# A change to a kernel

A Trainium2 kernel in raw Bass. Each change is traced through the code before it is run; then its result is given, and at the end why.

## The inputs

From the reference program:

~~~python
kernel_name = 'mk_adj_resnorm_d4_adj_r2_406b77'
~~~

The reference program's inputs, by name, type and shape:

~~~text
x: float32 [128, 128, 256]
adj: float32 [128, 128, 128]
nodemask: bool [128, 128]
L0_gnn_W_qkv: float32 [256, 1536]
L0_gnn_W_out: float32 [512, 256]
L0_gnn_b_out: float32 [256]
L1_gnn_W: float32 [256, 512]
L2_gnn_Wv: float32 [256, 256]
L2_gnn_bv: float32 [256]
L2_gnn_aw: float32 [512, 1]
L2_gnn_ab: float32 [1]
L2_gnn_Wk: float32 [3, 256, 256]
L2_gnn_bk: float32 [3, 256]
L3_gnn_W: float32 [256, 256]
L3_gnn_a: float32 [512, 1]
~~~

## The kernel

This version passes the check below. Parts that the changes do not touch are left out, as marked.

~~~python
from contextlib import ExitStack
import concourse.bass as bass
from concourse import mybir
F32 = mybir.dt.float32
BF16 = mybir.dt.bfloat16
F16 = mybir.dt.float16
U8 = mybir.dt.uint8
ALU = mybir.AluOpType
ACT = mybir.ActivationFunctionType
AX = mybir.AxisListType
B = 128
N = 128
D = 256
KT = D // 128
HEADS = 8
DH = 64
INNER = HEADS * DH
PAIRS = HEADS // 2
UH = 4
SCALE = DH**-0.5
# ... lines 21 to 23 left out
HEADROOM = 2.0**-10
TINY = 1e-30
BANK = 512
def wait(eng, sem, count):
    if not isinstance(count, int) or count > 0:
        eng.wait_ge(sem, count)
class Chain:
    def __init__(self, eng, sem, per=0, missing=0):
        self.eng, self.sem, self.per, self.missing, self.n, self.at = eng, sem, per, missing, 0, 0
    def begin(self, step):
        first = isinstance(step, int) and step == 0
        self.at, self.n = (0 if first else step * self.per - self.missing), 0
    def mark(self, ins):
        ins.then_inc(self.sem, 1)
        self.n += 1
        return self.at + self.n
    def settle(self, count):
        self.eng.wait_ge(self.sem, count)
    def link(self, ins):
        self.settle(self.mark(ins))
    def end(self, step):
        first = isinstance(step, int) and step == 0
# ... lines 46 to 52 left out
def program(nc, x, adj, adj_t, nodemask, w_qkv, w_out, b_out, w1_t, wv, bv, aw, ab, wk, bk, w3, a3, out):
    with ExitStack() as top:
# ... lines 55 to 59 left out
        layer0(nc, x_res, ident, consts, x, adj, nodemask, w_qkv, w_out, b_out)
# ... lines 61 to 63 left out
def tools(nc, tag):
    ctx = ExitStack()
    def sb(name, shape, dt=F32):
        return ctx.enter_context(nc.sbuf_tensor(f"{tag}_{name}", shape, dt))
    def bank(name):
        return ctx.enter_context(nc.psum_tensor(f"{tag}_ps_{name}", [128, BANK], F32))
    return ctx, sb, bank
def layer0(nc, x_res, ident, consts, x, adj, nodemask, w_qkv, w_out, b_out):
    minus_half, minus_one = consts
    GROUPS = B // 2
    UNITS = 2 * B
    ctx, sb, bank = tools(nc, "a")
# ... lines 76 to 81 stand in the diff
        mask_u8 = sb("mask_u8", [B, N], U8)
        mask_f = sb("mask_f", [B, N])
        neg_bf = sb("neg_bf", [B, N], BF16)
        row_lambda = sb("row_lambda", [N, B])
        row_uniform = sb("row_uniform", [N, B])
        x_in = [sb(f"x_in{p}", [N, 2, D]) for p in range(2)]
        xb = [sb(f"xb{p}", [N, 2, D]) for p in range(2)]
        adj_in = [sb(f"adj_in{p}", [N, 2, N]) for p in range(2)]
# ... lines 90 to 93 left out
        xT_hi = sb("xT_hi", [128, KT, 2 * N], F16)
        xT_lo = sb("xT_lo", [128, KT, 2 * N], F16)
# ... lines 96 to 104 left out
        kT = [sb(f"kT{p}", [128, PAIRS, 2, 2, N]) for p in range(2)]
        v_sb = [sb(f"v{p}", [N, 2, INNER]) for p in range(2)]
# ... lines 107 to 119 left out
        ps_out = [bank(f"out{i}") for i in range(2)]
        ps_proj = [bank(f"proj{i}") for i in range(2)]
        sem = lambda name: ctx.enter_context(nc.semaphore(f"a_{name}"))
        w_loaded, zeroed, sel_made, mask_made, mask_turned, tables = map(sem, "w_loaded zeroed sel_made mask_made mask_turned tables".split())
        x_loaded = [sem(f"x_loaded{p}") for p in range(2)]
        adj_loaded = [sem(f"adj_loaded{p}") for p in range(2)]
        proj_done, projA, projD = map(sem, "proj_done projA projD".split())
        scores, max_done, exp_done, attn, turned, turned_sb = map(sem, "scores max_done exp_done attn turned turned_sb".split())
# ... lines 128 to 139 stand in the diff
            return not isinstance(t, int) or 2 * t + r < GROUPS
        def copied(eng, m, chunk):
            who, k = COPY[chunk]
            wait(eng, projA if who == "A" else projD, PER[who] * m + k)
        block = nc.Block()
# ... lines 145 to 163 stand in the diff
                steps(sp, GROUPS // 2, load)
            @block.gpsimd
            def _(pool):
                nc.gpsimd.memset(ident[:], 0.0).then_inc(zeroed, 1)
                nc.gpsimd.memset(minus_one[:], -1.0)
                nc.gpsimd.memset(headroom[:], HEADROOM).then_inc(zeroed, 1)
                nc.gpsimd.memset(minus_half[:], -0.5).then_inc(zeroed, 1)
                pool.wait_ge(zeroed, 3)
                nc.gpsimd.affine_select(out=ident[:], in_=ident[:], compare_op=ALU.not_equal, fill=1.0, base=0,
                                        pattern=[[-1, 128]], channel_multiplier=1).then_inc(sel_made, 1)
                def add_bias(t, r):
# ... lines 175 to 181 stand in the diff
                    m, p, k = group(t, r)
                    pool.wait_ge(adj_loaded[p], 32 * (k + 1))
                    pool.wait_ge(e_done, m + 1)
                    wait(pool, attn, 4 * (m - 1))
                    steps_of_gate = [(e_adj[:], adj_in[p][:], ALU.add), (gate[p][:], mrow[:], ALU.mult)]
                    if isinstance(m, int) and m == 0:
                        pool.wait_ge(tables, 1)
                    for table, op in ((row_lambda, ALU.mult), (row_uniform, ALU.add)):
                        steps_of_gate.append((gate[p][:], table[:, bass.ds(2 * m, 2)].unsqueeze(2).to_broadcast([N, 2, N]), op))
                    for i, (in0, in1, op) in enumerate(steps_of_gate):
                        last = nc.gpsimd.tensor_tensor(gate[p][:], in0, in1, op)
                        if i < 3:
                            pool.drain()
                    last.then_inc(gate_done, 1)
                def rstd_of(g, p):
                    wait(pool, var_done, g + 1)
                    nc.gpsimd.tensor_tensor(rstd[p][:], veps[p][:], minus_half[:], ALU.pow).then_inc(rstd_done, 1)
                def spread(t, r):
                    pool.wait_ge(x_most_done, 2 * t + r + 1)
# ... lines 201 to 209 stand in the diff
                def body(t):
                    for p in range(2):
                        m = 2 * t + p
                        if there(t, p + 1):
                            prepare(t, p + 1)
                        if there(t, p + 2):
                            spread(t, p + 2)
                        if there(t, p + 1):
                            add_bias(t, p + 1)
                        if not isinstance(t, int) or m > 0:
# ... lines 220 to 224 left out
            def _(act):
                def copy_chunk(t, r, chunk):
# ... lines 227 to 229 left out
                    if chunk == X:
                        act.wait_ge(scale_done, m + 1)
                        nc.scalar.mul(xT_hi[:].rearrange("p k n -> p (k n)"), src[:], x_inv[:]).then_inc(projA, 1)
                        return
                    if chunk == KB:
                        pairs = src[:].rearrange("p (c g n) -> p c g n", c=2, g=2)
                        nc.scalar.mul(kT[p][0:64, 2:4, :, 0, :], pairs[0:64], back[p][0:64, :])
                        nc.scalar.mul(kT[p][64:128, 2:4, :, 1, :], pairs[64:128], back[p][64:128, :]).then_inc(projA, 1)
                        return
                    if chunk in (QA, QB):
                        c = 0 if chunk == QA else 2
                        dst, scale = qT[p][:, c:c + 2, :].rearrange("p c n -> p (c n)"), back_q[p]
                    else:
                        dst, scale = v_sb[p][:, chunk - V0, :], back[p]
                    nc.scalar.mul(dst, src[:], scale[:]).then_inc(projA, 1)
                def exp_adj(t, r):
                    m, p, k = group(t, r)
                    act.wait_ge(adj_loaded[p], 32 * (k + 1))
                    wait(act, gate_done, m)
                    nc.scalar.copy(mrow[:], mrow_in[p][:])
                    nc.scalar.activation(e_adj[:], adj_in[p][:], ACT.Exp, scale=-1.0).then_inc(e_done, 1)
                def exp_scores(u, p):
                    act.wait_ge(max_done, u + 1)
                    for h in range(UH):
# ... lines 254 to 259 stand in the diff
                exp_scores(0, 0)
                copy_chunk(0, 1, X)
                copy_chunk(0, 1, QA)
                def body(t):
                    for r in range(2):
                        for u in range(4):
                            unit = 8 * t + 4 * r + u
                            if not isinstance(unit, int) or unit + 1 < UNITS:
# ... lines 268 to 271 left out
                            if early[1] != KA and there(t, r + early[0]):
                                copy_chunk(t, r + early[0], early[1])
                            if u == 0 and there(t, r + 1):
                                exp_adj(t, r + 1)
                            act.wait_ge(ctx_done, unit + 1)
                            nc.scalar.copy(ctxT[64:128, :, :], ps_ctx[64:128, :].rearrange("p (c h n) -> p c h n", c=2, h=2)[:, :, 1, :]).then_inc(ctx_hi, 1)
                            if late and there(t, r + late[0]):
                                copy_chunk(t, r + late[0], late[1])
                steps(act, GROUPS // 2, body)
# ... lines 281 to 300 stand in the diff
                    dve.wait_ge(x_loaded[p], 16 * (k + 1))
                    nc.vector.tensor_reduce(x_most[:], x_in[p][:], op=ALU.max, axis=AX.XY, apply_absolute_value=True).then_inc(x_most_done, 1)
                def scale_of(t, r):
                    m, p, _ = group(t, r)
                    dve.wait_ge(x_spread, m + 1)
                    chain.link(nc.vector.tensor_scalar(x_scale[:], x_max[:], TINY, None, ALU.max))
                    nc.vector.reciprocal(x_inv[:], x_scale[:])
                    nc.vector.tensor_scalar(back_q[p][:], x_scale[:], w.scale[:], SCALE, ALU.mult, ALU.mult)
                    nc.vector.tensor_scalar(back[p][:], x_scale[:], w.scale[:], None, ALU.mult).then_inc(scale_done, 1)
                def copy_x_lo(t, r):
# ... lines 311 to 313 left out
                    nc.vector.scalar_tensor_tensor(out=xT_lo[:].rearrange(flat), in0=ps_proj[(r + X) % 2][:], scalar=x_inv[:],
                                                   in1=xT_hi[:].rearrange(flat), op0=ALU.mult, op1=ALU.subtract).then_inc(projD, 1)
                def copy_ka(t, r):
                    m, p, _ = group(t, r)
                    dve.wait_ge(proj_done, 7 * m + KA + 1)
                    src = ps_proj[(r + KA) % 2][:].rearrange("p (c g n) -> p c g n", c=2, g=2)
                    nc.vector.tensor_scalar(kT[p][0:64, 0:2, :, 0, :], src[0:64], back[p][0:64, :], None, ALU.mult)
                    nc.vector.tensor_scalar(kT[p][64:128, 0:2, :, 1, :], src[64:128], back[p][64:128, :], None, ALU.mult).then_inc(projD, 1)
                def maximum(u, p):
                    dve.wait_ge(scores, u + 1)
                    nc.vector.tensor_reduce(negmax[p][:], ps_score[p][:].rearrange("p (h n) -> p h n", h=UH), op=ALU.max, axis=AX.X,
                                            negate=True).then_inc(max_done, 1)
                def inverse(u, p):
                    dve.wait_ge(exp_done, u + 1)
                    return chain.mark(nc.vector.reciprocal(rinv[:], rowsum[p][:]))
                def factor(g, found):
                    chain.settle(found)
                    return chain.mark(nc.vector.tensor_scalar(rinv[:], rinv[:], row_lambda[:, bass.ds(g, 1)], None, ALU.mult))
                def weigh(p, gp, gg, found):
                    chain.settle(found)
                    for h in range(UH):
                        last = nc.vector.scalar_tensor_tensor(out=prob[p][:, h, :], in0=prob[p][:, h, :], scalar=rinv[:, h:h + 1],
                                                              in1=gate[gp][:, gg, :], op0=ALU.mult, op1=ALU.add)
                    last.then_inc(attn, 1)
                def residual(g, p, gg):
                    dve.wait_ge(out_done, g + 1)
                    nc.vector.tensor_tensor(y[gg][:], ps_out[gg][:, 0:D], xb[p][:, gg, :], ALU.add).then_inc(res_done, 1)
                    dve.wait_ge(res_done, g + 1)
                    nc.vector.bn_stats(stats[:], y[gg][:])
                    dve.drain()
                    chain.link(nc.vector.bn_aggr(mv[gg][:], stats[:]))
                    nc.vector.tensor_scalar(veps[gg][:], mv[gg][:, 1:2], LN_EPS, None, ALU.add).then_inc(var_done, 1)
                def norm(g, gg):
                    dve.wait_ge(rstd_done, g + 1)
                    nc.vector.tensor_scalar(x_res[:, bass.ds(g, 1), :].rearrange("p a d -> p (a d)"), y[gg][:], mv[gg][:, 0:1], rstd[gg][:],
# ... lines 349 to 357 stand in the diff
                dve.wait_ge(gate_done, 1)
                weigh(0, 0, 0, found)
                maximum(1, 1)
                scale_of(0, 1)
                copy_x_lo(0, 1)
                prologue = chain.n
                chain.per, chain.missing = 8 * 2 + 4 + 2, 1
                def body(t):
                    chain.begin(t)
                    chain.at = chain.at + prologue
                    for r in range(2):
                        n = 2 * t + r
                        for u in range(4):
                            unit = 4 * n + u
                            early = BESIDE[u][0]
                            more = not isinstance(t, int) or unit + 1 < UNITS
                            before = not isinstance(t, int) or n > 0
                            if more:
                                found = inverse(unit + 1, (u + 1) % 2)
# ... lines 377 to 387 left out
                            if not isinstance(t, int) or unit + 2 < UNITS:
# ... lines 389 to 391 left out
                            if u == 0:
                                if there(t, r + 1):
                                    copy_ka(t, r + 1)
                                if there(t, r + 2):
                                    magnitude(t, r + 2)
                            if u == 1:
                                if there(t, r + 2):
                                    scale_of(t, r + 2)
                                else:
                                    chain.link(nc.vector.memset(x_scale[:], 0.0))
# ... lines 402 to 407 left out
                    if not (isinstance(t, int) and t > 0):
# ... lines 409 to 414 left out
            def _(pe):
# ... lines 416 to 418 left out
                def chunk(t, r, c):
# ... lines 420 to 426 left out
                    if c == X:
                        pe.wait_ge(x_loaded[p], 16 * (k + 1))
                        for kt in range(KT):
                            for g in range(2):
                                last = nc.tensor.transpose(dst[:, (2 * kt + g) * N:(2 * kt + g + 1) * N],
                                                           x_in[p][:, g, kt * 128:(kt + 1) * 128], ident[:])
                    elif c in (V0, V1):
                        last = split_product(nc, dst[:], [[v[:, kt, (c - V0) * N:(c - V0 + 1) * N] for kt in range(KT)] for v in (xT_hi, xT_lo)],
                                             [[v[:, kt, 2 * INNER:3 * INNER] for kt in range(KT)] for v in (w.hi, w.lo)])
                    else:
                        if c == QA:
                            copied(pe, m, X)
                        first = (0 if c in (QA, QB) else INNER) + (0 if c in (QA, KA) else 2 * 128)
                        for i in range(2):
                            columns = slice(first + i * 128, first + (i + 1) * 128)
                            last = split_product(nc, dst[:, i * 2 * N:(i + 1) * 2 * N],
                                                 [[v[:, kt, columns] for kt in range(KT)] for v in (w.hi, w.lo)],
                                                 [[v[:, kt, :] for kt in range(KT)] for v in (xT_hi, xT_lo)])
                    last.then_inc(proj_done, 1)
                def score(t, r, u):
# ... lines 447 to 453 left out
                    nc.tensor.matmul(dst[:], sel_bf[:, bass.ds(g, 1)].to_broadcast([B, 128]),
                                     neg_bf[:].unsqueeze(1).to_broadcast([B, UH, N]), start=True, stop=True)
                    for i in range(2):
                        c = 2 * (u % 2) + i
                        last = nc.tensor.matmul(dst[:, i * 2 * N:(i + 1) * 2 * N], qT[p][:, c, (u // 2) * N:(u // 2 + 1) * N],
                                                kT[p][:, c, u // 2, :, :], start=False, stop=True, skip_group_check=True)
                    last.then_inc(scores, 1)
                def turn(unit, u):
                    pe.wait_ge(attn, unit + 1)
                    wait(pe, turned_sb, unit)
                    for h in range(UH):
# ... lines 465 to 470 stand in the diff
                chunk(0, 1, X)
                chunk(0, 1, QA)
                turn(0, 0)
                def body(t):
                    for r in range(2):
                        n = 2 * t + r
                        for u in range(4):
# ... lines 478 to 483 left out
                            if not isinstance(t, int) or unit + 2 < UNITS:
# ... lines 485 to 492 left out
                            for i in range(2):
                                c = 2 * (u % 2) + i
                                last = nc.tensor.matmul(ps_ctx[:, i * 2 * N:(i + 1) * 2 * N], v_sb[r][:, gg, c * 128:(c + 1) * 128],
                                                        probT[:, 2 * i:2 * i + 2, :], start=True, stop=True)
                            last.then_inc(ctx_done, 1)
                            if late and there(t, r + late[0]):
                                chunk(t, r + late[0], late[1])
                            if u >= 2 and (not isinstance(t, int) or unit + 1 < UNITS):
# ... lines 501 to 505 left out
                            for i in range(2):
                                c = 2 * (u % 2) + i
                                last = nc.tensor.matmul(ps_out[gg][:, 0:D], ctxT[:, i, :], wout_sb[:, c, :],
                                                        start=c == 0, stop=c == PAIRS - 1)
                            if u % 2 == 1:
                                last.then_inc(out_done, 1)
                steps(pe, GROUPS // 2, body)
class Norm:
    def __init__(self, nc, sb, sem, consts):
# ... lines 515 to 522 left out
        self.y_done, self.var_done, self.rstd_done, self.ln_done = map(sem, "y_done var_done rstd_done ln_done".split())
# ... lines 524 to 532 left out
    def root(self, pool, g, r):
# ... lines 534 to 536 left out
        self.nc.gpsimd.tensor_tensor(self.shift[r][:], self.mv[r][:, 0:1], self.rstd[r][:], ALU.mult)
        pool.drain()
        self.nc.gpsimd.tensor_tensor(self.shift[r][:], self.shift[r][:], self.minus_one[:], ALU.mult).then_inc(self.rstd_done, 1)
    def result(self, act, dst, g, r):
        act.wait_ge(self.rstd_done, g + 1)
        self.nc.scalar.activation(dst, self.y[r][:], ACT.Identity, bias=self.shift[r][:], scale=self.rstd[r][:]).then_inc(self.ln_done, 1)
class Split:
    def __init__(self, sb, tag, columns, groups, raw=None):
        self.raw = sb(f"{tag}_raw", [128, KT, columns]) if raw is None else raw
        self.hi = sb(f"{tag}_hi", [128, KT, columns], F16)
        self.lo = sb(f"{tag}_lo", [128, KT, columns], F16)
# ... lines 548 to 550 left out
        self.scale = sb(f"{tag}_scale", [128, n])
        self.inverse = sb(f"{tag}_inverse", [128, n])
    def magnitudes(self, nc):
        for i, (a, b) in enumerate(self.groups):
            last = nc.vector.tensor_reduce(self.most[:, i:i + 1], self.raw[:, :, a:b], op=ALU.max, axis=AX.XY, apply_absolute_value=True)
        return last
    def spread(self, nc):
        return nc.gpsimd.partition_all_reduce(self.scale[:], self.most[:], 128, bass.bass_isa.ReduceOp.max)
    def divide(self, nc, link):
        link(nc.vector.tensor_scalar(self.scale[:], self.scale[:], HEADROOM, TINY, ALU.mult, ALU.max))
        link(nc.vector.reciprocal(self.inverse[:], self.scale[:]))
        for i, (a, b) in enumerate(self.groups):
            link(nc.vector.tensor_scalar(self.hi[:, :, a:b], self.raw[:, :, a:b], self.inverse[:, i:i + 1], None, ALU.mult))
            link(nc.vector.scalar_tensor_tensor(out=self.lo[:, :, a:b], in0=self.raw[:, :, a:b], scalar=self.inverse[:, i:i + 1],
                                                in1=self.hi[:, :, a:b], op0=ALU.mult, op1=ALU.subtract))
def split_product(nc, dst, left, right):
    passes = [(kt, a, b) for kt in range(KT) for a, b in ((0, 0), (0, 1), (1, 0))]
    for i, (kt, a, b) in enumerate(passes):
        last = nc.tensor.matmul(dst, left[a][kt], right[b][kt], start=i == 0, stop=i == len(passes) - 1)
    return last
def graph_of(x_res, g):
    return x_res[:, bass.ds(g, 1), :].rearrange("p a d -> p (a d)")
class Feed:
    def __init__(self, nc, sb, sem, bank, ident, x_res, adj_t):
        self.nc, self.ident, self.x_res, self.adj_t = nc, ident, x_res, adj_t
        self.x_in = [sb(f"x_in{p}", [N, 2, D]) for p in range(2)]
        self.adj_in = [sb(f"adj_in{p}", [N, 2, N]) for p in range(2)]
        self.hi = [sb(f"xT_hi{p}", [128, KT, 2 * N], F16) for p in range(2)]
        self.lo = [sb(f"xT_lo{p}", [128, KT, 2 * N], F16) for p in range(2)]
        self.ps = bank("x")
        self.turned, self.hi_done, self.lo_done = map(sem, "x_turned x_hi x_lo".split())
        self.x_loaded = [sem(f"x_loaded{p}") for p in range(2)]
        self.adj_loaded = [sem(f"adj_loaded{p}") for p in range(2)]
    def load(self, sp, adj_used, per_group):
        def load_x(m, p):
            wait(sp, self.turned, m - 1)
            sp.dma_start(self.x_in[p][:], self.x_res[:, bass.ds(2 * m, 2), :]).then_inc(self.x_loaded[p], 16)
        def body(t):
            for p in range(2):
# ... lines 590 to 592 left out
                wait(sp, adj_used, per_group * (m - 1))
                sp.dma_start(self.adj_in[p][:], self.adj_t[:, bass.ds(2 * m, 2), :]).then_inc(self.adj_loaded[p], 16)
        load_x(0, 0)
        steps(sp, B // 4, body)
    def transpose(self, pe, t, q):
        m, p, k = 2 * t + q, q % 2, t + q // 2
        pe.wait_ge(self.x_loaded[p], 16 * (k + 1))
        wait(pe, self.lo_done, m)
        for kt in range(KT):
            for g in range(2):
                last = self.nc.tensor.transpose(self.ps[:, (2 * kt + g) * N:(2 * kt + g + 1) * N],
                                                self.x_in[p][:, g, kt * 128:(kt + 1) * 128], self.ident[:])
        last.then_inc(self.turned, 1)
    def copy_hi(self, act, t, q):
        act.wait_ge(self.turned, 2 * t + q + 1)
        self.nc.scalar.copy(self.hi[q % 2][:].rearrange("p k n -> p (k n)"), self.ps[:]).then_inc(self.hi_done, 1)
    def copy_lo(self, dve, t, q):
        dve.wait_ge(self.hi_done, 2 * t + q + 1)
        flat = "p k n -> p (k n)"
        self.nc.vector.tensor_tensor(self.lo[q % 2][:].rearrange(flat), self.ps[:], self.hi[q % 2][:].rearrange(flat),
                                     ALU.subtract).then_inc(self.lo_done, 1)
    def graph(self, q, p):
        return [[w[q][:, kt, p * N:(p + 1) * N] for kt in range(KT)] for w in (self.hi, self.lo)]
def there(g):
    return not isinstance(g, int) or 0 <= g < B
def layer1(nc, x_res, ident, consts, adj_t, w1_t):
    DEG_EPS = 1e-6
    ctx, sb, bank = tools(nc, "b")
    with ctx:
        sem = lambda name: ctx.enter_context(nc.semaphore(f"b_{name}"))
# ... lines 623 to 629 left out
        w_loaded, w_most, w_spread, set_up, w_ready, proj_done, proj_sb, agg_done, z_done, dve_chain = map(
            sem, "w_loaded w_most w_spread set_up w_ready proj_done proj_sb agg_done z_done dve_chain".split())
        feed = Feed(nc, sb, sem, bank, ident, x_res, adj_t)
        ln = Norm(nc, sb, sem, consts)
        with nc.Block() as block:
            @block.sync
            def _(sp):
                halves = w1_t.rearrange("(h k p) o -> p k h o", h=2, p=128)
                for h in range(2):
                    sp.dma_start(w.raw[:, :, (1 - h) * D:(2 - h) * D], halves[:, :, h, :]).then_inc(w_loaded, 16)
                feed.load(sp, agg_done, 2)
            @block.gpsimd
            def _(pool):
                pool.wait_ge(w_most, 1)
                w.spread(nc).then_inc(w_spread, 1)
# ... lines 645 to 652 left out
            def _(act):
                feed.copy_hi(act, 0, 0)
                def body(t):
                    for r in range(4):
# ... lines 657 to 660 left out
                        if isinstance(t, int) and g == 0:
                            act.wait_ge(w_ready, 1)
                        wait(act, z_done, g - 1)
                        nc.scalar.mul(xw[r % 2][:, :, 0:D], ps_proj[r % 2][:].rearrange("p (h d) -> p h d", h=2), w.scale[:]).then_inc(proj_sb, 1)
# ... lines 665 to 671 left out
            def _(dve):
                dve.wait_ge(w_loaded, 32)
                w.magnitudes(nc).then_inc(w_most, 1)
                setup = Chain(dve, set_up)
                for p in range(2):
                    setup.link(nc.vector.memset(xw[p][:, :, D:D + 1], 1.0))
                dve.wait_ge(w_spread, 1)
                w.divide(nc, setup.link)
                nc.vector.memset(deg[:], 0.0).then_inc(w_ready, 1)
# ... lines 681 to 683 left out
                def body(t):
                    chain.begin(t)
                    for r in range(4):
                        g, p, last = 4 * t + r, r % 2, (r - 1) % 4
# ... lines 688 to 692 left out
                        if stats:
                            halves = ln.halves(dve, chain, g - 1, last)
                        chain.settle(floor)
                        inverse = chain.mark(nc.vector.reciprocal(rdeg[:], deg[:]))
                        if stats:
                            chain.settle(halves)
                        chain.settle(inverse)
                        nc.vector.scalar_tensor_tensor(out=z[:], in0=ps_agg[p][:, 0:D], scalar=rdeg[:], in1=xw[p][:, 1, 0:D],
                                                       op0=ALU.mult, op1=ALU.add).then_inc(z_done, 1)
                        if stats:
                            whole = ln.whole(chain, last)
# ... lines 704 to 707 left out
                        if stats:
                            ln.variance(chain, last, whole)
                    if not (isinstance(t, int) and t > 0):
# ... lines 711 to 717 left out
            def _(pe):
# ... lines 719 to 726 left out
                pe.wait_ge(w_ready, 1)
                def body(t):
                    for r in range(4):
# ... lines 730 to 735 left out
                        split_product(nc, ps_proj[p][:], feed.graph(q, p), [[v[:, kt, :] for kt in range(KT)] for v in (w.hi, w.lo)]).then_inc(proj_done, 1)
# ... lines 737 to 740 left out
def layer2(nc, x_res, ident, consts, adj_t, wv, bv, aw, ab, wk, bk):
# ... lines 742 to 744 left out
    ctx, sb, bank = tools(nc, "c")
    with ctx:
        sem = lambda name: ctx.enter_context(nc.semaphore(f"c_{name}"))
# ... lines 748 to 750 left out
        wv_sb = sb("wv", [128, KT, D])
# ... lines 752 to 775 left out
        w_loaded, w_most, w_spread, set_up, w_ready, dve_chain = map(sem, "w_loaded w_most w_spread set_up w_ready dve_chain".split())
        a_done, b_done, y2_sb, y01_sb, y0_biased, s_done, s_turned, leaky_done, e_done, alpha_done = map(
            sem, "a_done b_done y2_sb y01_sb y0_biased s_done s_turned leaky_done e_done alpha_done".split())
        ay_done, z_done, az_done, h_done = map(sem, "ay_done z_done az_done h_done".split())
        feed = Feed(nc, sb, sem, bank, ident, x_res, adj_t)
        ln = Norm(nc, sb, sem, consts)
        WEIGHTS = 8 * 16
        with nc.Block() as block:
            @block.sync
            def _(sp):
                wk_v = wk.rearrange("c (k p) o -> c p k o", p=128)
                sp.dma_start(wa.raw[:, :, 0:D], wk_v[2]).then_inc(w_loaded, 16)
                sp.dma_start(wb.raw[:, :, 0:D], wk_v[0]).then_inc(w_loaded, 16)
                sp.dma_start(wb.raw[:, :, D:2 * D], wk_v[1]).then_inc(w_loaded, 16)
                sp.dma_start(wv_sb[:], wv.rearrange("(k p) o -> p k o", p=128)).then_inc(w_loaded, 16)
                sp.dma_start(aw_bc[:], aw.rearrange("(c o) a -> a c o", c=2).to_broadcast([128, 2, D])).then_inc(w_loaded, 16)
                sp.dma_start(bv_bc[:], bv.unsqueeze(0).to_broadcast([128, D])).then_inc(w_loaded, 16)
                sp.dma_start(bk_bc[:], bk.unsqueeze(0).to_broadcast([128, K, D])).then_inc(w_loaded, 16)
                sp.dma_start(ab_bc[:], ab.unsqueeze(0).to_broadcast([128, 1])).then_inc(w_loaded, 16)
                feed.load(sp, alpha_done, 2)
            @block.gpsimd
            def _(pool):
                pool.wait_ge(w_most, 1)
                wa.spread(nc)
                wb.spread(nc).then_inc(w_spread, 1)
                pool.wait_ge(w_ready, 1)
# ... lines 802 to 810 left out
                def weigh(t, r):
# ... lines 812 to 816 left out
                    nc.gpsimd.tensor_tensor(alpha[r][:], e_leaky[r % 2][:], feed.adj_in[r // 2][:, r % 2, :], ALU.mult).then_inc(alpha_done, 1)
# ... lines 818 to 822 left out
            def _(act):
                feed.copy_hi(act, 0, 0)
                act.wait_ge(w_ready, 1)
                def body(t):
                    for r in range(4):
# ... lines 828 to 832 left out
                        nc.scalar.activation(s_low[p][:], ps_a[p][:, D:D + 1], ACT.Identity, bias=shift_low[:], scale=low_scale[:])
                        nc.scalar.activation(s_col[p][:], ps_a[p][:, D:D + 2], ACT.Identity, bias=shift[:], scale=wa.scale[:, 1:2]).then_inc(s_done, 1)
                        wait(act, ay_done, g - 1)
                        nc.scalar.mul(y2[r % 2][:, 0:D], ps_a[r % 2][:, 0:D], wa.scale[:, 0:1]).then_inc(y2_sb, 1)
# ... lines 837 to 839 left out
                        nc.scalar.activation(e_low[p][:], ps_s[:, 0:N], ACT.Exp, bias=s_low[p][:], scale=SLOPE).then_inc(e_done, 1)
                        act.wait_ge(b_done, g + 1)
                        wait(act, h_done, g - 3)
                        nc.scalar.mul(y01[r][:].rearrange("p c d -> p (c d)"), ps_b[r % 2][:], wb.scale[:]).then_inc(y01_sb, 1)
# ... lines 844 to 850 left out
            def _(dve):
                dve.wait_ge(w_loaded, WEIGHTS)
                setup = Chain(dve, set_up)
                for c in range(2):
                    for k in range(KT):
                        setup.link(nc.vector.tensor_tensor(prod[:], wv_sb[:, k, :], aw_bc[:, c, :], ALU.mult))
                        setup.link(nc.vector.reduce_sum(wa.raw[:, k, D + c:D + c + 1], prod[:], AX.X))
                wa.magnitudes(nc)
                wb.magnitudes(nc).then_inc(w_most, 1)
                setup.link(nc.vector.tensor_tensor(prod[:], aw_bc[:, 0, :], aw_bc[:, 1, :], ALU.add))
                setup.link(nc.vector.tensor_tensor(prod[:], prod[:], bv_bc[:], ALU.mult))
                setup.link(nc.vector.reduce_sum(shift[:], prod[:], AX.X))
                setup.link(nc.vector.tensor_scalar(shift[:], shift[:], ab_bc[:], 0.5, ALU.add, ALU.mult))
                setup.link(nc.vector.tensor_scalar(shift_low[:], shift[:], SLOPE, None, ALU.mult))
                setup.link(nc.vector.tensor_tensor(b_sum[:], bk_bc[:, 0, :], bk_bc[:, 1, :], ALU.add))
                setup.link(nc.vector.tensor_tensor(b_sum[:], b_sum[:], bk_bc[:, 2, :], ALU.add))
                for p in range(2):
                    setup.link(nc.vector.memset(y2[p][:, D:D + 1], 1.0))
                dve.wait_ge(w_spread, 1)
                wa.divide(nc, setup.link)
                setup.link(nc.vector.tensor_scalar(low_scale[:], wa.scale[:, 1:2], SLOPE, None, ALU.mult))
                wb.divide(nc, setup.link)
                nc.vector.memset(row[:], 0.0).then_inc(w_ready, 1)
                feed.copy_lo(dve, 0, 0)
                chain = Chain(dve, dve_chain, per=4 * (2 + ln.MARKS), missing=2 * 2 + 4 * ln.MARKS)
                def body(t):
# ... lines 877 to 879 left out
                    if not (isinstance(t, int) and t > 0):
                        chain.end(t)
                def slot(t, r, new=True):
# ... lines 883 to 891 left out
                    if there(g - 3):
                        dve.wait_ge(az_done, g - 2)
                        dve.wait_ge(y0_biased, g - 2)
                        nc.vector.scalar_tensor_tensor(out=h[1 - p][:], in0=ps_az[:, 0:D], scalar=rrow[r3][:], in1=y01[r3][:, 0, :],
                                                       op0=ALU.mult, op1=ALU.add).then_inc(h_done, 1)
                    if there(g - 2):
                        chain.settle(floor)
                        inverse = chain.mark(nc.vector.reciprocal(rrow[r2][:], row[:]))
                    if there(g - 4):
                        halves = ln.halves(dve, chain, g - 4, r4)
                    if there(g - 2):
                        chain.settle(inverse)
                        nc.vector.scalar_tensor_tensor(out=z[p][:], in0=ps_ay[:, 0:D], scalar=rrow[r2][:], in1=y01[r2][:, 1, :],
                                                       op0=ALU.mult, op1=ALU.add).then_inc(z_done, 1)
# ... lines 906 to 926 left out
            def _(pe):
                feed.transpose(pe, 0, 0)
                pe.wait_ge(w_ready, 1)
# ... lines 930 to 938 left out
                def body(t):
                    for r in range(4):
# ... lines 941 to 946 left out
                        split_product(nc, ps_a[p][:, 0:D + 2], feed.graph(q, p), [[v[:, kt, :] for kt in range(KT)] for v in (wa.hi, wa.lo)]).then_inc(a_done, 1)
                        wait(pe, y01_sb, g - 1)
                        split_product(nc, ps_b[p][:], feed.graph(q, p), [[v[:, kt, :] for kt in range(KT)] for v in (wb.hi, wb.lo)]).then_inc(b_done, 1)
                        pe.wait_ge(s_done, g + 1)
                        wait(pe, e_done, g)
                        nc.tensor.transpose(ps_s[:, 0:N], s_col[p][:, 1:2].to_broadcast([N, N]), ident[:]).then_inc(s_turned, 1)
# ... lines 953 to 960 left out
def layer3(nc, x_res, ident, consts, adj_t, w3, a3, out):
    SLOPE = 0.2
    NEG = -9000000000000000.0
    ctx, sb, bank = tools(nc, "d")
    with ctx:
        sem = lambda name: ctx.enter_context(nc.semaphore(f"d_{name}"))
# ... lines 967 to 987 left out
        w_loaded, w_most, w_spread, set_up, w_ready, dve_chain = map(
            sem, "w_loaded w_most w_spread set_up w_ready dve_chain".split())
        w_done, s_done, s_turned, logit_done, max_done, e_done, weight_done, wh_sb, h_done, below_done, eh_done, pos_done, pen_done = map(
            sem, "w_done s_done s_turned logit_done max_done e_done weight_done wh_sb h_done below_done eh_done pos_done pen_done".split())
        stored = [sem(f"stored{p}") for p in range(4)]
        feed = Feed(nc, sb, sem, bank, ident, x_res, adj_t)
        ln = Norm(nc, sb, sem, consts)
        with nc.Block() as block:
            @block.sync
            def _(sp):
                sp.dma_start(w.raw[:, :, 0:D], w3.rearrange("(k p) o -> p k o", p=128)).then_inc(w_loaded, 16)
                sp.dma_start(a_bc[:], a3.rearrange("(c o) a -> a c o", c=2).to_broadcast([128, 2, D])).then_inc(w_loaded, 16)
                feed.load(sp, pen_done, 1)
            @block.gpsimd
            def _(pool):
                pool.wait_ge(w_most, 1)
                w.spread(nc).then_inc(w_spread, 1)
# ... lines 1005 to 1022 left out
            def _(act):
# ... lines 1024 to 1026 left out
                def slot(t, r, new=True):
# ... lines 1028 to 1030 left out
                    if there(g - 1):
                        act.wait_ge(weight_done, g)
                        nc.scalar.mul(wh[1 - p][:], ps_w[(r - 1) % 4][:, 0:D], weight[1 - p][:]).then_inc(wh_sb, 1)
                    if there(g - 2):
                        act.wait_ge(h_done, g - 1)
                        nc.scalar.activation(below[p][:], ps_h[p][:, 0:D], ACT.Relu, scale=-1.0).then_inc(below_done, 1)
                    if there(g - 7):
                        act.wait_ge(ln.ln_done, g - 6)
                        act.dma_start(out[bass.ds(g - 7, 1)].rearrange("a n d -> (a n) d"), o_sb[(r - 7) % 4][:]).then_inc(stored[(r - 7) % 4], 16)
# ... lines 1040 to 1042 left out
                    if there(g - 2):
                        act.wait_ge(below_done, g - 1)
                        wait(act, ln.y_done, g - 3)
                        nc.scalar.activation(e_h[p][:], below[p][:], ACT.Exp, scale=-1.0).then_inc(eh_done, 1)
# ... lines 1047 to 1059 left out
            def _(dve):
                dve.wait_ge(w_loaded, 32)
                setup = Chain(dve, set_up)
                for c in range(2):
                    for k in range(KT):
                        setup.link(nc.vector.tensor_tensor(prod[:], w.raw[:, k, 0:D], a_bc[:, c, :], ALU.mult))
                        setup.link(nc.vector.reduce_sum(w.raw[:, k, D + c:D + c + 1], prod[:], AX.X))
                w.magnitudes(nc).then_inc(w_most, 1)
                dve.wait_ge(w_spread, 1)
                w.divide(nc, setup.link)
                nc.vector.memset(r_sum[:], 0.0).then_inc(w_ready, 1)
                feed.copy_lo(dve, 0, 0)
                chain = Chain(dve, dve_chain, per=4 * (2 + ln.MARKS), missing=1 + 4 * ln.MARKS)
                def slot(t, r, new=True):
                    g, p, q = 4 * t + r, r % 2, r // 2
                    if new and p == 0:
                        dve.wait_ge(feed.adj_loaded[q], 16 * (t + 1))
                        nc.vector.tensor_scalar(penalty[q][:], feed.adj_in[q][:], 0.5, NEG, ALU.is_le, ALU.mult).then_inc(pen_done, 1)
                    if new:
                        dve.wait_ge(w_done, g + 1)
                        nc.vector.tensor_scalar(s_col[p][:], ps_w[r][:, D:D + 2], w.scale[:, 1:2], None, ALU.mult).then_inc(s_done, 1)
                    if there(g - 4):
                        halves = ln.halves(dve, chain, g - 4, r)
                    if there(g - 1):
                        dve.wait_ge(e_done, g)
                        inverse = chain.mark(nc.vector.reciprocal(r_sum[:], e_sum[1 - p][:]))
# ... lines 1086 to 1095 left out
                    if there(g - 1):
                        chain.settle(inverse)
                        nc.vector.tensor_scalar(weight[1 - p][:], r_sum[:], w.scale[:, 0:1], None, ALU.mult).then_inc(weight_done, 1)
# ... lines 1099 to 1108 left out
                    if new:
                        chain.settle(slope)
                        nc.vector.tensor_reduce(negmax[p][:], leaky[p][:], op=ALU.max, axis=AX.X, negate=True).then_inc(max_done, 1)
# ... lines 1112 to 1127 left out
            def _(pe):
                feed.transpose(pe, 0, 0)
                pe.wait_ge(w_ready, 1)
# ... lines 1131 to 1134 left out
                def project(t, r):
# ... lines 1136 to 1139 left out
                    split_product(nc, ps_w[r % 4][:, 0:D + 2], feed.graph(q % 2, r % 2),
                                  [[v[:, kt, :] for kt in range(KT)] for v in (w.hi, w.lo)]).then_inc(w_done, 1)
                project(0, 0)
                def body(t):
                    for r in range(4):
# ... lines 1145 to 1147 left out
                        nc.tensor.transpose(ps_s[:, 0:N], s_col[p][:, 0:1].to_broadcast([N, N]), ident[:]).then_inc(s_turned, 1)
# ... lines 1149 to 1190 left out
~~~

## The check

Each version is built for the chip and then run in the instruction-level simulator with its race detector on. The run must end, and the outputs must be finite and agree with the reference within bounds. A version can fail by a data race, a semaphore race, a deadlock, NaN or inf, wrong values, a read of memory that it has not written, or a refusal by the build. The simulator fills memory that was never written with NaN and refuses most reads of bytes that still belong to an earlier tile.

## Change 1, to the kernel above

~~~diff
--- before.py
+++ after.py
@@ -76,6 +76,8 @@
     with ctx:
         w_raw = x_res[:, B - KT * 3 * INNER // D:B, :].rearrange("p g d -> p (g d)").rearrange("p (k c) -> p k c", k=KT)
         w = Split(sb, "w", 3 * INNER, [(0, 3 * INNER)], raw=w_raw)
+        w_mosts = sb("w_mosts", [128, KT])
+        w_maxima = sb("w_maxima", [128, KT])
         wout_sb = sb("wout", [128, PAIRS, D])
         b_bc = sb("b_bc", [128, D])
         sel_bf = sb("sel_bf", [B, B], BF16)
@@ -128,12 +130,17 @@
         ctx_done, ctx_lo, ctx_hi, out_done, res_done = map(sem, "ctx_done ctx_lo ctx_hi out_done res_done".split())
         e_done, gate_done, xb_done, var_done, rstd_done, ln_done = map(sem, "e_done gate_done xb_done var_done rstd_done ln_done".split())
         dve_chain = sem("dve_chain")
+        qkv_loaded = [sem(f"qkv_loaded{k}") for k in range(KT)]
+        mask_loaded, w_hi_done, w_ready, w_scaled = map(sem, "mask_loaded w_hi_done w_ready w_scaled".split())
         w_most, w_spread, x_most_done, x_spread, scale_done = map(sem, "w_most w_spread x_most_done x_spread scale_done".split())
         X, QA, KA, QB, KB, V0, V1 = range(7)
         COPY = {X: ("D", 1), QA: ("A", 2), KA: ("D", 2), QB: ("A", 3), KB: ("A", 4), V0: ("A", 5), V1: ("A", 6)}
         PER = {"A": 6, "D": 2}
         BESIDE = [((1, KA), (1, QB)), ((1, KB), (1, V0)), ((1, V1), (2, X)), ((2, QA), None)]
-        WEIGHTS = (6 + 1 + 1 + 1) * 16
+        def part(weights, i):
+            return weights.rearrange("p k (h i d) -> p i k h d", i=3, d=DH)[:, i]
+        def part_out(weights, i):
+            return weights[:, :, i * INNER:(i + 1) * INNER].rearrange("p k (h d) -> p k h d", d=DH)
         def group(t, r):
             return 2 * t + r, r % 2, t + r // 2
         def there(t, r):
@@ -145,19 +152,19 @@
         with block:
             @block.sync
             def _(sp):
-                cols = w_qkv.rearrange("(k p) (h i d) -> p k i h d", p=128, i=3, d=DH)
+                sp.dma_start(mask_u8[:], nodemask).then_inc(mask_loaded, 16)
+                sp.dma_start(x_in[0][:], x[0:2].rearrange("g n d -> n g d")).then_inc(x_loaded[0], 16)
                 for k in range(KT):
-                    for i in range(3):
-                        sp.dma_start(w_raw[:, k, i * INNER:(i + 1) * INNER].rearrange("p (h d) -> p h d", d=DH), cols[:, k, i]).then_inc(w_loaded, 16)
+                    sp.dma_start(w_raw[:, k, :], w_qkv[k * 128:(k + 1) * 128, :]).then_inc(qkv_loaded[k], 16)
+                sp.dma_start(b_bc[:], b_out.unsqueeze(0).to_broadcast([128, D])).then_inc(w_loaded, 16)
                 sp.dma_start(wout_sb[:], w_out.rearrange("(c p) n -> p c n", p=128)).then_inc(w_loaded, 16)
-                sp.dma_start(b_bc[:], b_out.unsqueeze(0).to_broadcast([128, D])).then_inc(w_loaded, 16)
-                sp.dma_start(mask_u8[:], nodemask).then_inc(w_loaded, 16)
                 def load(t):
                     for p in range(2):
                         m = 2 * t + p
                         wait(sp, xb_done, m - 1)
                         wait(sp, proj_done, 7 * (m - 2) + 1)
-                        sp.dma_start(x_in[p][:], x[bass.ds(2 * m, 2)].rearrange("g n d -> n g d")).then_inc(x_loaded[p], 16)
+                        if not isinstance(m, int) or m > 0:
+                            sp.dma_start(x_in[p][:], x[bass.ds(2 * m, 2)].rearrange("g n d -> n g d")).then_inc(x_loaded[p], 16)
                         wait(sp, gate_done, m - 1)
                         sp.dma_start(adj_in[p][:], adj[bass.ds(2 * m, 2)].rearrange("g i j -> i g j")).then_inc(adj_loaded[p], 16)
                         sp.dma_start(mrow_in[p][:], nodemask[bass.ds(2 * m, 2)].unsqueeze(0).to_broadcast([N, 2, N])).then_inc(adj_loaded[p], 16)
@@ -175,7 +182,7 @@
                     m, p, k = group(t, r)
                     pool.wait_ge(x_loaded[p], 16 * (k + 1))
                     if isinstance(m, int) and m == 0:
-                        pool.wait_ge(w_loaded, WEIGHTS)
+                        pool.wait_ge(w_loaded, 32)
                     wait(pool, res_done, 2 * m - 2)
                     nc.gpsimd.tensor_tensor(xb[p][:], x_in[p][:], b_bc[:].unsqueeze(1).to_broadcast([N, 2, D]), ALU.add).then_inc(xb_done, 1)
                 def prepare(t, r):
@@ -201,9 +208,9 @@
                     nc.gpsimd.tensor_tensor(x_least[:], x_most[:], headroom[:], ALU.mult)
                     pool.drain()
                     nc.gpsimd.partition_all_reduce(x_max[:], x_least[:], 128, bass.bass_isa.ReduceOp.max).then_inc(x_spread, 1)
+                spread(0, 0)
                 pool.wait_ge(w_most, 1)
-                w.spread(nc).then_inc(w_spread, 1)
-                spread(0, 0)
+                nc.gpsimd.partition_all_reduce(w_maxima[:], w_mosts[:], 128, bass.bass_isa.ReduceOp.max).then_inc(w_spread, 1)
                 spread(0, 1)
                 add_bias(0, 0)
                 prepare(0, 0)
@@ -254,6 +261,9 @@
                         last = nc.scalar.activation(prob[p][:, h, :], ps_score[p][:, h * N:(h + 1) * N], ACT.Exp,
                                                     bias=negmax[p][:, h:h + 1], accum_out=rowsum[p][:, h:h + 1])
                     last.then_inc(exp_done, 1)
+                act.wait_ge(w_scaled, 1)
+                for i in range(3):
+                    nc.scalar.mul(part_out(w.hi, i), part(w_raw, i), w.inverse[:]).then_inc(w_hi_done, 1)
                 exp_adj(0, 0)
                 for chunk in (X, QA, QB, KB, V0, V1):
                     copy_chunk(0, 0, chunk)
@@ -281,20 +291,17 @@
             @block.vector
             def _(dve):
                 setup = Chain(dve, mask_made)
-                dve.wait_ge(w_loaded, WEIGHTS)
+                for p in range(2):
+                    setup.link(nc.vector.memset(kT[p][:], 0.0))
+                dve.wait_ge(mask_loaded, 16)
                 setup.link(nc.vector.tensor_copy(mask_f[:], mask_u8[:]))
                 setup.link(nc.vector.tensor_scalar(neg_bf[:], mask_f[:], -1.0, BIG, ALU.add, ALU.mult))
                 dve.wait_ge(sel_made, 1)
                 setup.link(nc.vector.tensor_copy(sel_bf[:], ident[0:B, 0:B]))
-                for p in range(2):
-                    setup.link(nc.vector.memset(kT[p][:], 0.0))
                 dve.wait_ge(mask_turned, 1)
                 nc.vector.tensor_scalar(row_lambda[:], ps_out[0][:, 0:B], LAMBDA, None, ALU.mult)
                 nc.vector.tensor_scalar(row_uniform[:], ps_out[0][:, 0:B], -LAMBDA / N, LAMBDA / N, ALU.mult, ALU.add).then_inc(tables, 1)
                 dve.wait_ge(tables, 1)
-                w.magnitudes(nc).then_inc(w_most, 1)
-                dve.wait_ge(w_spread, 1)
-                w.divide(nc, setup.link)
                 chain = Chain(dve, dve_chain)
                 def magnitude(t, r):
                     m, p, k = group(t, r)
@@ -349,9 +356,22 @@
                                             ALU.subtract, ALU.mult).then_inc(ln_done, 1)
                 chain.begin(0)
                 magnitude(0, 0)
+                for k in range(KT):
+                    dve.wait_ge(qkv_loaded[k], 16)
+                    last = nc.vector.tensor_reduce(w_mosts[:, k:k + 1], w_raw[:, k, :], op=ALU.max, axis=AX.X, apply_absolute_value=True)
+                last.then_inc(w_most, 1)
+                dve.wait_ge(w_spread, 1)
+                setup.link(nc.vector.tensor_scalar(w.scale[:], w_maxima[:, 0:1], w_maxima[:, 1:2], None, ALU.max))
+                setup.link(nc.vector.tensor_scalar(w.scale[:], w.scale[:], HEADROOM, TINY, ALU.mult, ALU.max))
+                nc.vector.reciprocal(w.inverse[:], w.scale[:]).then_inc(w_scaled, 1)
                 scale_of(0, 0)
                 magnitude(0, 1)
                 copy_x_lo(0, 0)
+                dve.wait_ge(w_scaled, 1)
+                for i in range(3):
+                    dve.wait_ge(w_hi_done, i + 1)
+                    nc.vector.scalar_tensor_tensor(out=part_out(w.lo, i), in0=part(w_raw, i), scalar=w.inverse[:], in1=part_out(w.hi, i),
+                                                   op0=ALU.mult, op1=ALU.subtract).then_inc(w_ready, 1)
                 copy_ka(0, 0)
                 maximum(0, 0)
                 found = factor(0, inverse(0, 0))
@@ -465,6 +485,8 @@
                         last = nc.tensor.transpose(ps_probT[:, h * N:(h + 1) * N], prob[u % 2][:, h, :], ident[:])
                     last.then_inc(turned, 1)
                 for c in range(7):
+                    if c in (QA, KA, V0):
+                        pe.wait_ge(w_ready, {QA: 1, KA: 2, V0: 3}[c])
                     chunk(0, 0, c)
                 score(0, 0, 0)
                 score(0, 0, 1)
~~~

### Trace

1. Hunks in order.
 - Tiles: `w_mosts` and `w_maxima`, [128, 2] F32 each, 8 bytes a partition.
 - Names: semaphores `qkv_loaded[0..1]`, `mask_loaded`, `w_hi_done`, `w_ready`, `w_scaled`; views `part`, `part_out`; `WEIGHTS` removed.
 - SP: mask first, `x_in[0]` hoisted, two contiguous w_qkv loads, then b_bc and wout on `w_loaded`; `load` skips x for m = 0.
 - Pool: `add_bias` waits for 32; `spread(0, 0)` comes before the weight reduce, which now uses the new tiles.
 - ACT: three muls write `w.hi` ahead of `exp_adj(0, 0)`.
 - DVE: kT memsets first, a wait on the mask alone, the weight maximum and scale after `magnitude(0, 0)`, three `w.lo` instructions after `copy_x_lo(0, 0)`.
 - PE: `w_ready` waits before QA, KA and V0.

2. Is the weight layout still right? `w_raw` starts at row 128 - 2*1536//256 = 116 of x_res; 12 rows of 256 give 3072 = 2*1536 elements. The new load puts the 1536 DRAM columns unchanged into `w_raw[:, k, :]`. `part` splits them as `(h i d)` with i=3, d=64, so h=8, exactly the split of the old `cols`. `part_out(.., i)` writes columns i*512..i*512+511 as (h d). Both sides are [128, 2, 8, 64]. PE takes Q at 0, K at 512 and V at 1024, as before.

3. Are these operands legal? The source has k step 1536, h step 192, d step 1; since 8*192 = 1536, k and h collapse. The destination's h and d collapse to 512. Uncollapsed, there are three free dims; collapsed, there are two on each side. All tensors start at partition 0 in SBUF, so the different-quadrant hang of VectorE in the Trainium skill cannot arise. ACT takes `w.inverse[:]` as a [128, 1] scale, as in its other muls.

4. DMA counts. `mask_loaded` gets 16 and DVE waits for 16. Each `qkv_loaded[k]` gets 16 from one DMA, so no partial increments of another DMA can fill the wait. `w_loaded` gets b_bc plus wout = 32, and the wait takes the full 32. `x_loaded[0]`: the hoisted DMA gives 16 for k=0; `load(0)` with m=0 skips its own; m=2 gives 32, and its readers wait 16*(1+1). For m=1 the x DMA remains. No group is loaded twice or missed, given that t=0 reaches `load` as an integer, as the `m == 0` guards also need.

5. wout used to be ordered by the DVE wait on all weights. Who orders it now? Pool waits `w_loaded` 32 in `add_bias(0, 0)`, then runs `prepare(0, 0)`, which raises `gate_done` to 1. DVE waits for that before `weigh(0, 0, 0, found)`, which raises `attn`; PE's `turn(0, 0)` waits `attn` 1, and the first matmul on `wout_sb` comes in the body after it. That chain closes it. b_bc is read by pool itself, after the same wait.

6. Weight maximum. DVE: `magnitude(0, 0)` waits x_loaded[0] 16 and raises x_most_done to 1. The loop waits for `qkv_loaded[0]`, reduces into column 0, waits for `qkv_loaded[1]`, reduces into column 1, and raises w_most to 1. Pool: `spread(0, 0)` needs x_most_done 1, already issued without any pool dependency; then w_most 1, then `w_maxima`, then w_spread 1. DVE waits for w_spread 1. There is no cycle. Pool's `headroom` and identity setup precede all this through zeroed 3.

7. Same-engine reads, where the Trainium skill says DRAIN does not make a VectorE read-after-write safe. `w.scale` is written under `setup.link`, rewritten under a second link, and only then read by `reciprocal`. `scale_of(0, 0)` reads `w.scale` after that link. `w.inverse` is read by DVE after `dve.wait_ge(w_scaled, 1)`. max(0.., 1..)*HEADROOM, clamped at TINY, equals the old scale, because the maximum over all columns is the maximum of the two k parts.

8. `x_most`, `x_max` and x_least are single. `magnitude(0, 1)` overwrites x_most after `scale_of(0, 0)` waited x_spread 1, so pool's read is over. `spread(0, 1)` rewrites x_max after x_most_done 2, which follows the linked read of x_max on DVE. Moving the weight reduce between the spreads touches neither.

9. ACT prologue: wait w_scaled 1, which implies both qkv loads landed; three muls take w_hi_done to 3. Then `exp_adj(0, 0)` needs adj_loaded[0] 32, which SP issues with no wait for m=0. The X copy needs proj_done 1 (PE's X chunk has no w_ready wait) and scale_done 1. Scale_done needs x_spread 1 only. Then projA 1, DVE's `copy_x_lo` to projD 1, and the w.lo loop with w_hi_done 1, 2, 3, giving w_ready 1, 2, 3. PE at QA needs w_ready 1 and the X copies; all are reachable.

10. The PE waits by part: QA uses Q (1), KA uses K (2), QB uses Q and KB uses K (both covered), V0/V1 use V (3). w.hi reaches PE through w_hi_done, DVE's wait, then w_ready. DVE next waits proj_done 3 in `copy_ka`; PE reaches KA on w_ready 2 and ACT's QA copy, with DVE's lo loop done independently of PE's QA and KA chunks. No cycle. Later groups come in PE program order after these waits.

11. Is `w_raw` overwritten by `norm` too early? x_res row 116 is written by DVE for g=116; DVE waited w_hi_done 3 in the prologue, so ACT's reads are complete. DVE's own reads come before the reciprocal marked in `inverse(0, 0)`, and DVE waits for that mark in `factor`, before any `norm`.

12. mask_made was counted mask_f=1, neg_bf=2, sel_bf=3, kT=4, 5. Now it is kT=1, 2, mask_f=3, neg_bf=4, sel_bf=5. PE's wait before the mask transpose lies in left-out lines 416 to 418. With a count of 5 all is ordered. With a count of 1, PE would read mask_f before it is written; with 3, mask_f is done but ident would need its own sel_made wait. The deciding line is left out, so this remains an open risk. A wait above 5 could not have stood: DVE stops at mask_turned with the count at 5 in both versions.

13. kT writes: the memsets are linked, and ACT's KB copy follows proj_done 5, whose matmuls follow w_ready from DVE. `setup` and `chain` are separate counters, so `prologue = chain.n` keeps its value: the moved setup links do not enter it. `missing` is unaffected.

14. Other former dependents of the big wait: mask_u8 has its own semaphore; the printed users of `mrow_in` wait adj_loaded. `w.most` is left unused and nobody printed reads it. Space grows by 16 bytes before padding.

15. Weighing: no printed line breaks. The riskiest new access is PE's read of `w.hi`, now written by ACT, closed by `dve.wait_ge(w_hi_done, i + 1)` together with `pe.wait_ge(w_ready, ...)`. The remaining doubt is the unseen count on mask_made, whose failure would be a race on mask_f or ident. The forecast is a pass.

Verdict before the run: it passes the check (chance of passing: 75 in 100).

### Result

The version passed the check.

## Why change 1 passed

A near version failed with a data race:

~~~text
RaceCondition: Single-core race (core 0)
WRITE(a_x_max) without proper synchronization with prior op READ(a_x_max) which is DVE instruction #15, but this WRITE is only synchronized with DVE instructions through #11.
Prior Instruction I-767 : DVE TensorScalarPtr wait:S[a_x_spread]>=1 out=[dt.float32@a_x_scale_set:[[1, 128], [1, 1]]] in=[dt.float32@a_x_max_set:[[1, 128], [1, 1]], 0.000000000000000000000000000001] op0=AluOpType.max reverse0=False op1=AluOpType.bypass reverse1=False apply_transpose=False is_tensor_scalar_addr=False is_scalar_tensor_tensor=False is_tensor_tensor_scan=False negate_second_output=False  update:S[a_dve_chain]++1
[cut]
~~~

From that version to this one:

~~~diff
--- before.py
+++ after.py
@@ -304,7 +304,5 @@
                 dve.wait_ge(tables, 1)
                 chain = Chain(dve, dve_chain)
-                def magnitude(t, r, after=0):
-                    if after:
-                        dve.wait_ge(x_spread, after)
+                def magnitude(t, r):
                     m, p, k = group(t, r)
                     dve.wait_ge(x_loaded[p], 16 * (k + 1))
@@ -363,5 +361,4 @@
                     last = nc.vector.tensor_reduce(w_mosts[:, k:k + 1], w_raw[:, k, :], op=ALU.max, axis=AX.X, apply_absolute_value=True)
                 last.then_inc(w_most, 1)
-                magnitude(0, 1, after=1)
                 dve.wait_ge(w_spread, 1)
                 setup.link(nc.vector.tensor_scalar(w.scale[:], w_maxima[:, 0:1], w_maxima[:, 1:2], None, ALU.max))
@@ -369,4 +366,5 @@
                 nc.vector.reciprocal(w.inverse[:], w.scale[:]).then_inc(w_scaled, 1)
                 scale_of(0, 0)
+                magnitude(0, 1)
                 copy_x_lo(0, 0)
                 dve.wait_ge(w_scaled, 1)
~~~

The tight place is the single buffer `x_max`. Pool's `spread(0, 1)` rewrites it as soon as `x_most_done` reaches 2, and that wait is Pool's only printed guard against DVE's read in `scale_of(0, 0)`.

In this version `magnitude(0, 1)`, which raises `x_most_done` to 2, stands after `scale_of(0, 0)`. There the read of `x_max` goes through `chain.link`, so DVE has waited for its completion before it issues that magnitude.

The near version issued `magnitude(0, 1, after=1)` before `dve.wait_ge(w_spread, 1)`. Its extra wait on `x_spread` protected `x_most`, which Pool had finished reading, but said nothing of DVE's later read of `x_max`. Pool could then write `x_max` while that read was pending.

The message names this pair: a WRITE of `a_x_max` against DVE instruction #15, the `max` with TINY into `a_x_scale`, with DVE ordered only through #11. The early magnitude is likely #11: two linked scale instructions and the reciprocal lie between it and #15.

The deciding rule, from the message and the code, is that a wait orders only what completed before its increment.

On a chip. No chip run of this version is shown, and a pass in the simulator leaves that open.

The trace in hindsight. The forecast was right. Step 8 decided it: `spread(0, 1)` rewrites `x_max` "after x_most_done 2, which follows the linked read of x_max on DVE". That is the order the near version lacked.

Three side remarks were too strong, without changing the outcome. Step 6 says that the first `x_most_done` comes without any Pool dependency, but `magnitude(0, 0)` stands after `dve.wait_ge(sel_made, 1)`, which Pool raises; Pool does so before `spread(0, 0)`, so there is still no cycle. Step 9 says that `scale_done` needs `x_spread` 1 only, but in DVE's order `scale_of(0, 0)` also stands behind `dve.wait_ge(w_spread, 1)`. Step 10 says that PE reaches KA on ACT's QA copy, but by `ps_proj[(r + KA) % 2]` KA reuses the bank of X, not that of QA; the wait itself is left out. Recounted: `w_raw` starts at row 116, `mask_made` stands at 5 when DVE waits for `mask_turned` and two later links take it to 7, `w_loaded` ends at 32, and `copy_ka` waits for 3.

Step 12 rested on the left-out `mask_made` wait. The result shows that no race arises there in the simulator; the count itself remains unprinted.

To carry over. When a producer's step is moved earlier on its engine, list every single buffer that the awakened engine will rewrite, and check that the moved increment still follows the last read of each, not only of the buffer that the step itself writes.
